# Transformer stack with layernorm, attention, ternary MLP and gated cumulative sum

A Trainium2 kernel in raw Bass, and a series of changes to it. Each change is traced through the code, then its result is given.

The kernel runs as a series of stages over an activation `X` kept in SBUF, each with one instruction stream per engine, ordered by explicit semaphore counts. Many matrix operands are split into a high and a low part, so that `product` can combine matmuls of both in PSUM. `attention` loops over groups with `Fori`: the tensor engine makes scores, the scalar engine exponentiates them into a ring of `NE` buffers, the tensor engine multiplies by V, and the vector engine stages the sums that the sync engine stores. `ternary_mlp` covers the expert dimension in four quarters of 16 steps, where `up_gate` fills PSUM, the scalar and vector engines form `hid`, `hh` and `hl`, and `down` accumulates into `ps_y`. Several counters open above zero, so that the first waits in a loop pass without a special case.

## The inputs

The reference program's inputs, by name, type and shape:

~~~text
L0_attn_x: float32 [1, 2048, 512]
L0_attn_wq: float32 [512, 512]
L0_attn_wk: float32 [512, 128]
L0_attn_wv: float32 [512, 128]
L0_attn_wo: float32 [512, 512]
L0_ffn_W_up: float32 [2048, 512]
L0_ffn_W_gate: float32 [2048, 512]
L0_ffn_W_down: float32 [512, 2048]
L1_attn_Wq: float32 [512, 512]
L1_attn_bq: float32 [512]
L1_attn_Wk: float32 [512, 512]
L1_attn_bk: float32 [512]
L1_attn_Wv: float32 [512, 512]
L1_attn_bv: float32 [512]
L1_attn_Wg: float32 [512, 512]
L1_attn_bg: float32 [512]
L1_ffn_Wa: float32 [512, 1536]
L1_ffn_Wp: float32 [512, 512]
L1_ffn_w_std: float32 [16]
L1_ffn_w_rec: float32 [16]
~~~

## The kernel

This version passes the check below. Parts that the changes do not touch are left out, as marked.

~~~python
from contextlib import ExitStack
import numpy as np
import concourse.bass as bass
from concourse import mybir
F32 = mybir.dt.float32
F32R = mybir.dt.float32r
BF16 = mybir.dt.bfloat16
ALU = mybir.AluOpType
ACT = mybir.ActivationFunctionType
AX = mybir.AxisListType
P = 128
TOK = 2048
DIM = 512
KT = DIM // P
EXPERT = 2048
QT = TOK // P
CH = 512
NCH = TOK // CH
TPC = CH // P
NEG = -3.0e38
LN_EPS = 1e-5
QUANT_EPS = 1e-8
THRESHOLD = 0.1
# ... lines 24 to 26 left out
def chunk(c):
    return slice(c * CH, (c + 1) * CH)
# ... lines 29 to 81 left out
def reused(nc, keep, sems, name):
    if name not in sems:
        sems[name] = keep.enter_context(nc.semaphore(name))
    return sems[name]
LN_SEMS = ("mean", "centred", "squared", "var", "root", "inverse", "scaled", "high", "low")
def project0(nc, keep, A, X, xh, xl, ones_mean, eps, D):
    with ExitStack() as ctx:
        def sb(n, shape, dt=F32):
            return ctx.enter_context(nc.sbuf_tensor(f"p0_{n}", shape, dt))
        def psum(n, shape):
            return ctx.enter_context(nc.psum_tensor(f"p0_{n}", shape, F32))
        def sem(n):
            return keep.enter_context(nc.semaphore(f"p0_{n}"))
        COLS = QK0 + P
        PIECE = 1024
        NO = 3
# ... lines 98 to 113 left out
        S = {n: sem(n) for n in LN_SEMS}
# ... lines 115 to 184 left out
        def _(pool):
            for b in range(2):
                last = pool.memset(v_sb[b][:, :, :, 16:32], 1.0)
            last.then_inc(v_ones, 1)
            for n in range(len(tiles)):
                pool.wait_ge(high_done, n + 1)
                pool.tensor_tensor(ol[n % NO][:, :], rot[n % 2][:, :], oh[n % NO][:, :].bitcast(F32),
                                   ALU.subtract).then_inc(low_done, 1)
        @block.tensor
        def _(pe):
            L = [layernorm_steps(c, X, xh, xl, xc, sq, std, rstd, mean, var, ones_mean, eps, S) for c in range(NCH)]
# ... lines 196 to 224 left out
        def _(act):
            L = [layernorm_steps(c, X, xh, xl, xc, sq, std, rstd, mean, var, ones_mean, eps, S) for c in range(NCH)]
# ... lines 227 to 243 left out
            for k in range(KT):
                act.wait_ge(w_in[k], 16)
                act.activation(wh[:, k, :], w_raw[k % 2][:, :], ACT.Copy).then_inc(w_high, 1)
                if k == 0:
                    L[0]["root"](act)
# ... lines 249 to 272 left out
        def _(dve):
            L = [layernorm_steps(c, X, xh, xl, xc, sq, std, rstd, mean, var, ones_mean, eps, S) for c in range(NCH)]
            def rotate(c, p):
# ... lines 276 to 294 left out
                for i, (q, op) in enumerate(outs):
                    m = 5 * c + 2 * p + i
                    if m >= 2:
                        dve.wait_ge(low_done, m - 1)
                    dve.tensor_tensor(rot[m % 2][:, :], prod[:, q, :], prod[:, q + 1, :], op).then_inc(rotated, 1)
            L[0]["centre"](dve)
            for k in range(KT):
                dve.wait_ge(w_high, k + 1)
                dve.tensor_tensor(wl[:, k, :], w_raw[k % 2][:, :], wh[:, k, :].bitcast(F32), ALU.subtract)\
                    .then_inc(w_low, 1)
# ... lines 305 to 308 left out
            dve.wait_ge(sign_in, 16)
            dve.wait_ge(v_ones, 1)
            for c in range(NCH):
                more = c + 1 < NCH
# ... lines 313 to 322 left out
                if c >= 2:
                    dve.wait_ge(v_out[c % 2], 16)
                dve.tensor_copy(v_sb[c % 2][:, :, :, 0:16],
                                ps_v[:, :, :].rearrange("p t (j d) -> p j t d", j=8)).then_inc(v_staged, 1)
            dve.wait_ge(summed, n_pieces)
            dve.tensor_reduce(A["abs_sums"][:, :], parts[:, :, :], AX.X, ALU.add).then_inc(sums_done, 1)
PASS2_STEPS = [(c, t) for c in range(NCH) for t in range(TPC * (c + 1))]
PASS1_STEPS = [(i, kc) for i in range(QT) for kc in range(i // TPC + 1)]
STEPS = len(PASS2_STEPS)
EARLY_TILES = QT - TPC
EARLY_STEP = sum(i // TPC + 1 for i in range(EARLY_TILES)) - 1
FLIP_EARLY = EARLY_STEP + 3
FLIP_LATE = 2
LATE_CHUNK_STEP = PASS2_STEPS.index((NCH - 1, 0))
def attention(nc, keep, sems, name, cfg, q_d, k_d, v_d, o_d, m_d, neg_ident, band, block_ident, block_band):
    HG, KH, VH, DH, VW, SCALE = (cfg[k] for k in ("HG", "KH", "VH", "DH", "VW", "SCALE"))
    GROUPS = cfg["GROUPS"]
    PAIRS = HG // 2
    KC = 3 * DH
    CT = P // HG
    UNITS = STEPS * PAIRS
    ENTRIES = STEPS * HG + 2
    FIRST = STEPS * HG + 1
    NB = 3
    NE = 4
    EXP0, PV0, STAGED0, DMA0 = 2, 4, 1, 16
    LOADS = 5 * 16
    with ExitStack() as ctx:
        def sb(n, shape, dt=F32):
            return ctx.enter_context(nc.sbuf_tensor(f"{name}_{n}", shape, dt))
        def psum(n, shape):
            return ctx.enter_context(nc.psum_tensor(f"{name}_{n}", shape, F32))
        def sem(n):
            return reused(nc, keep, sems, f"attn_{n}")
# ... lines 357 to 379 left out
        rows_in = [sem(f"rows_in{i}") for i in range(2)]
        scores2 = sem("scores2")
        exp_done = sem("exp_done")
        pv_done = sem("pv_done")
        staged = sem("staged")
        stored = [sem(f"stored{i}") for i in range(2)]
        sp_passed, dve_passed = sem("sp_passed"), sem("dve_passed")
        block = ctx.enter_context(nc.Block())
        def first_col(c, t):
            return max(0, t - TPC * c) * P
        def bank1(entry, first=False):
            if entry >= NB or first:
                return entry % NB if not first else (entry + ENTRIES) % NB, entry - NB
            return entry, max(e for e in range(ENTRIES) if e % NB == entry) - ENTRIES
        def over_slots(eng, slot):
            turns = (GROUPS - 2) // 3
            with eng.Fori(0, turns) as turn:
                for s in range(3):
                    slot(turn, s)
            for s in range(2):
                slot(turns, s, last=s == 1, loads=False)
        @block.sync
        def _(sp):
# ... lines 403 to 414 left out
            def put_rows(g, set_, early, use):
                n = 0 if early else 1
                cols = slice(0, EARLY_TILES * P) if early else slice(EARLY_TILES * P, TOK)
                sp.wait_ge(taken1, use + 1)
                sp.sem_inc(sp_passed, 1)
                if not isinstance(use, int):
                    sp.wait_ge(rows_in[n], g * 16 + DMA0)
                    sp.sem_inc(sp_passed, 1)
                for part in range(2):
                    sp.dma_start(m_d[n][part], rows[early][part][:, :].bitcast(F32)).then_inc(rows_out[n], 16)
                sp.wait_ge(rows_out[n], g * 32 + (32 + DMA0))
                sp.sem_inc(sp_passed, 1)
                sp.dma_start(q_st[set_][96:98, :, cols].bitcast(F32),
                             m_d[n].rearrange("s (h i) q -> s h (i q)", h=HG)).then_inc(rows_in[n], 16)
            def store(g, c):
                b = c % 2
                sp.wait_ge(staged, g * NCH + (c + 1 + STAGED0))
                sp.sem_inc(sp_passed, 1)
                sp.dma_start(o_d[g, :, c * CH:(c + 1) * CH], o_sb[b][:, :]).then_inc(stored[b], 16)
            for counter in (*rows_in, *rows_out, *stored):
                sp.sem_inc(counter, DMA0)
            for s in range(2):
                sp.wait_ge(blank, s + 1)
                load(0, s, s)
            put_rows(0, 0, True, STEPS * HG)
            sp.wait_ge(blank, 3)
            def slot(turn, s, last=False, loads=True):
                g, set_ = turn * 3 + s, s % 3
                if loads:
                    sp.wait_ge(pv_done, g * STEPS + PV0)
                    sp.sem_inc(sp_passed, 1)
                    load(turn, s + 2, (s + 2) % 3)
                put_rows(g, set_, False, g * ENTRIES + (FIRST + (0 if last else FLIP_LATE * HG)))
                for c in range(NCH - 1):
                    store(g, c)
                if not last:
                    put_rows(g + 1, (s + 1) % 3, True, g * ENTRIES + (FIRST + (FLIP_EARLY + 1) * HG + 1))
                store(g, NCH - 1)
            over_slots(sp, slot)
            for b in range(2):
                sp.wait_ge(stored[b], 16 * NCH // 2 * GROUPS + DMA0)
        @block.gpsimd
        def _(pool):
            for s in range(3):
                for st in (q_st[s], k_st[s]):
                    pool.memset(st[(96 if KC == 96 else 0):P].bitcast(F32), 0.0).then_inc(cleared, 1)
                pool.wait_ge(cleared, 2 * (s + 1))
                pool.memset(k_st[s][96:98].bitcast(F32), 1.0).then_inc(blank, 1)
                pool.wait_ge(blank, s + 1)
        @block.scalar
        def _(act):
            act.sem_inc(exp_done, EXP0)
            def slot(turn, s, last=False, loads=True):
                g = turn * 3 + s
                unit = 0
                for n, (c, t) in enumerate(PASS2_STEPS):
                    off = first_col(c, t)
                    for pair in range(PAIRS):
                        act.wait_ge(scores2, g * UNITS + unit + 1)
                        if pair == 0:
                            act.wait_ge(pv_done, g * STEPS + n + 1 - NE // PAIRS + PV0)
                        act.activation(ex[unit % NE][:, :, off:CH], ps_s[unit % 2][:, :, off:CH], ACT.Exp,
                                       scale=SCALE).then_inc(exp_done, 1)
                        unit += 1
            over_slots(act, slot)
        @block.tensor
        def _(pe):
            pe.sem_inc(pv_done, PV0)
            def max_scores(base, entry, set_, i, kc, h, first=False):
                w = min(CH, (i + 1) * P - kc * CH)
                bank, before = bank1(entry, first)
                if not first or base + before >= 0:
                    pe.wait_ge(taken1, base + (before + 1))
                pe.matmul(ps_1[bank][:, 0:w], q_st[set_][0:96, h, i * P:(i + 1) * P],
                          k_st[set_][0:96, h % KH, kc * CH:kc * CH + w], start=True, stop=True)\
                    .then_inc(scores1, 1)
            def flip(base, entry, count, early, first=False):
# ... lines 492 to 494 left out
                bank, before = bank1(entry, first)
                pe.wait_ge(taken1, base + (before + 1))
                pe.matmul(ps_1[bank][0:k, 0:P], m[:, :, :].rearrange("p h i -> p (h i)"),
                          neg_ident[:, :], start=True, stop=True).then_inc(scores1, 1)
            def times_v(g, set_, n, par):
                c, t = PASS2_STEPS[n]
                off = first_col(c, t)
                pe.wait_ge(exp_done, g * UNITS + (n + 1) * PAIRS + EXP0)
                if t == 0:
                    pe.wait_ge(staged, g * NCH + (c + STAGED0))
                for h in range(HG):
                    mm = pe.matmul(ps_o[h * CT:h * CT + VW, off:CH], v_st[set_][:, h % VH, t, :],
                                   ex[(n * PAIRS + h // 2) % NE][:, h % 2, off:CH],
                                   start=t == 0, stop=t == TPC * c + TPC - 1)
                mm.then_inc(pv_done, 1)
            pe.wait_ge(landed[0], LOADS)
# ... lines 511 to 514 left out
            def slot(turn, s, last=False, loads=True):
                g, set_, nxt = turn * 3 + s, s, (s + 1) % 3
                base, entry = g * ENTRIES + FIRST, 0
                if not last:
                    pe.wait_ge(landed[nxt], (turn + (s + 1) // 3) * LOADS + LOADS)
                for n, (c, t) in enumerate(PASS2_STEPS):
                    heads1 = [] if last else list(range(HG))
                    if n == 0:
                        pe.wait_ge(rows_in[0], g * 16 + (16 + DMA0))
                    if n == LATE_CHUNK_STEP:
                        pe.wait_ge(rows_in[1], g * 16 + (16 + DMA0))
                    off = first_col(c, t)
                    for pair in range(PAIRS):
                        unit = n * PAIRS + pair
                        pe.wait_ge(exp_done, g * UNITS + (unit - 1) + EXP0)
                        for h in range(2):
                            mm = pe.matmul(ps_s[unit % 2][:, h, off:CH], k_st[set_][:, (2 * pair + h) % KH, t * P:(t + 1) * P],
# ... lines 532 to 549 left out
                        flip(base, entry, g * 2 + 3, True)
                        entry += 1
                times_v(g, set_, STEPS - 1, NCH - 1)
            over_slots(pe, slot)
        @block.vector
        def _(dve):
            dve.sem_inc(staged, STAGED0)
            dve.memset(mx_part[:, :, :, :], NEG).then_inc(part_init, 1)
            dve.wait_ge(part_init, 1)
            def maxima(base, entry, i, kc, first=False):
                w = min(CH, (i + 1) * P - kc * CH)
                for h in range(HG):
                    dve.wait_ge(scores1, base + (entry + h + 1))
# ... lines 563 to 576 left out
            def take_rows(base, entry, g, early, first=False):
                n = 0 if early else 1
                high, low = rows[early]
                bank = ps_1[bank1(entry, first)[0]][0:high.shape[0], 0:P]
                dve.wait_ge(scores1, base + (entry + 1))
                if not isinstance(g, int) or g > 0 or not early:
                    dve.wait_ge(rows_out[n], g * 32 + DMA0)
                dve.tensor_copy(high[:, :], bank).then_inc(row_high, 1)
                dve.wait_ge(row_high, g * 2 + (n + 1))
                dve.tensor_tensor(low[:, :], bank, high[:, :].bitcast(F32), ALU.subtract).then_inc(taken1, 1)
            def stage(g, c):
                dve.wait_ge(pv_done, g * STEPS + sum(cc <= c for cc, _ in PASS2_STEPS) + PV0)
                dve.wait_ge(stored[c % 2], g * (16 * NCH // 2) + (16 * (c // 2) + DMA0))
                dve.tensor_copy(o_sb[c % 2][:, :], ps_o[:, :]).then_inc(staged, 1)
            for n, (i, kc) in enumerate(PASS1_STEPS):
                maxima(FIRST, n * HG - FIRST, i, kc, True)
                if n == EARLY_STEP:
                    whole_max(FIRST, (n + 1) * HG - FIRST, True)
            whole_max(FIRST, -1, False)
# ... lines 596 to 617 left out
def ternary_mlp(nc, keep, A, X, xh, xl, ones, D):
    with ExitStack() as ctx:
        def sb(n, shape, dt=F32):
            return ctx.enter_context(nc.sbuf_tensor(f"mlp_{n}", shape, dt))
        def psum(n, shape):
            return ctx.enter_context(nc.psum_tensor(f"mlp_{n}", shape, F32))
        def sem(n):
            return keep.enter_context(nc.semaphore(f"mlp_{n}"))
        QUARTERS, ET = 4, EXPERT // P // 4
        STEPS_Q = NCH * ET
# ... lines 628 to 653 left out
        LEAD = 2
        MAT_Q = 3
        block = ctx.enter_context(nc.Block())
        @block.sync
        def _(sp):
            views = [D["wup"].rearrange("(k p) e -> p k e", p=P), D["wgate"].rearrange("(k p) e -> p k e", p=P)]
            def load(q, done):
                for i in range(3):
                    sp.wait_ge(quantised, done + i)
                    sp.sem_inc(passed_sp, 1)
                    src = views[i][:, :, bass.ds(q * CH, CH)] if i < 2 else \
                        D["wdown"][bass.ds(q * CH, CH), :].rearrange("(e p) d -> p e d", p=P)
                    sp.dma_start(raw[i][:, :, :], src).then_inc(raw_in[i], 16)
            for i in range(3):
                src = views[i][:, :, 0:CH] if i < 2 else D["wdown"][0:CH, :].rearrange("(e p) d -> p e d", p=P)
                sp.dma_start(raw[i][:, :, :], src).then_inc(raw_in[i], 16)
            with sp.Fori(0, QUARTERS // 2) as it:
                load(it * 2 + 1, it * (2 * MAT_Q) + 1)
                load(it * -2 + 2, it * (2 * MAT_Q) + (MAT_Q + 1))
        @block.tensor
        def _(pe):
            pe.matmul(ps_y[:, 0, 0:3], ones[:, :], A["abs_sums"][:, :], start=True, stop=True).then_inc(scale_sum, 1)
            pe.sem_inc(down_done, LEAD)
            pe.wait_ge(scale, 4)
            def up_gate(q, b, c, e):
                n = c * ET + e
                cols = slice(e * P, (e + 1) * P)
                for i, (bank, free, done) in enumerate(((ps_u, silu_done, up_done), (ps_g, hid_done, gate_done))):
                    pe.wait_ge(free, q * STEPS_Q + (n - 1 + LEAD))
                    for k in range(KT):
                        pe.matmul(bank[n % 2][:, :], w[b][i][:, k, cols], xh[:, k, chunk(c)], start=k == 0, stop=False)
                        mm = pe.matmul(bank[n % 2][:, :], w[b][i][:, k, cols], xl[:, k, chunk(c)],
                                       start=False, stop=k == KT - 1)
                    mm.then_inc(done, 1)
            def down(q, b, c, e):
                n = c * ET + e
                pe.wait_ge(low_done, q * STEPS_Q + (n + 1 + LEAD))
                if e == 0:
                    pe.wait_ge(y_taken, q * NCH + (c + LEAD))
                for m in range(KT):
                    cols = slice(m * P, (m + 1) * P)
                    pe.matmul(ps_y[:, m, :], w[b][2][:, e, cols], hh[n % 2][:, :], start=e == 0, stop=False)
                    mm = pe.matmul(ps_y[:, m, :], w[b][2][:, e, cols], hl[n % 2][:, :], start=False, stop=e == ET - 1)
                mm.then_inc(down_done, 1)
            with pe.Fori(0, QUARTERS // 2) as it:
                for b in range(2):
                    q = it * 2 + b
                    pe.wait_ge(quantised, q * MAT_Q + MAT_Q)
                    steps = [(c, e) for c in range(NCH) for e in range(ET)]
                    for n, (c, e) in enumerate(steps):
                        up_gate(q, b, c, e)
                        if n > 0:
                            down(q, b, *steps[n - 1])
                    down(q, b, *steps[-1])
        @block.scalar
        def _(act):
            act.sem_inc(silu_done, LEAD)
            act.wait_ge(scale, 4)
            with act.Fori(0, QUARTERS // 2) as it:
                for b in range(2):
                    q = it * 2 + b
                    for n in range(STEPS_Q):
                        done = q * STEPS_Q + (n + 1)
                        act.wait_ge(up_done, done)
                        act.wait_ge(hid_done, q * STEPS_Q + (n - 1 + LEAD))
                        act.activation(act_up[n % 2][:, :], ps_u[n % 2][:, :], ACT.Silu, scale=s[:, 0:1])\
                            .then_inc(silu_done, 1)
                        act.wait_ge(hid_done, done + LEAD)
                        act.wait_ge(down_done, q * STEPS_Q + (n - 1 + LEAD))
                        act.activation(hh[n % 2][:, :], hid[n % 2][:, :], ACT.Copy).then_inc(high_done, 1)
        @block.vector
        def _(dve):
            for counter in (hid_done, low_done, y_taken):
                dve.sem_inc(counter, LEAD)
            dve.wait_ge(scale_sum, 1)
            dve.tensor_scalar(s[:, :], ps_y[:, 0, 0:3], 1.0 / (EXPERT * DIM), QUANT_EPS, ALU.mult, ALU.add)\
                .then_inc(scale, 1)
            dve.wait_ge(scale, 1)
            dve.tensor_scalar(half[:, :], s[:, :], 0.5, None, ALU.mult).then_inc(scale, 1)
            dve.tensor_scalar(nhalf[:, :], s[:, :], -0.5, None, ALU.mult).then_inc(scale, 1)
            dve.tensor_tensor(out_scale[:, :], s[:, 1:2], s[:, 2:3], ALU.mult).then_inc(scale, 1)
            dve.wait_ge(scale, 4)
            def quantise(b, i, loads, before):
                dve.wait_ge(raw_in[i], loads)
                if not isinstance(before, int) or before > 0:
                    dve.wait_ge(quantised, before)
                dve.tensor_scalar(shift[:, :, :], raw[i][:, :, :], half[:, i:i + 1], -1.0, ALU.is_gt, ALU.add)\
                    .then_inc(shifted, 1)
                dve.wait_ge(shifted, before + 1)
                dve.scalar_tensor_tensor(out=w[b][i][:, :, :], in0=raw[i][:, :, :], scalar=nhalf[:, i:i + 1],
                                         in1=shift[:, :, :], op0=ALU.is_ge, op1=ALU.add).then_inc(quantised, 1)
            def add_chunk(q, c):
                dve.wait_ge(down_done, q * STEPS_Q + ((c + 1) * ET + LEAD))
                for m in range(KT):
                    last = dve.scalar_tensor_tensor(out=X[:, m, chunk(c)], in0=ps_y[:, m, :], scalar=out_scale[:, 0:1],
                                                    in1=X[:, m, chunk(c)], op0=ALU.mult, op1=ALU.add)
                last.then_inc(y_taken, 1)
            for i in range(3):
                quantise(0, i, 16, i)
            with dve.Fori(0, QUARTERS // 2) as it:
                for b in range(2):
                    q = it * 2 + b
                    for n in range(STEPS_Q):
                        c, e = n // ET, n % ET
                        done = q * STEPS_Q + (n + 1)
                        dve.wait_ge(silu_done, done + LEAD)
                        dve.wait_ge(gate_done, done)
                        dve.wait_ge(low_done, q * STEPS_Q + (n + LEAD))
                        dve.tensor_tensor(hid[n % 2][:, :], ps_g[n % 2][:, :], act_up[n % 2][:, :], ALU.mult)\
                            .then_inc(hid_done, 1)
                        dve.wait_ge(high_done, done)
                        dve.tensor_tensor(hl[n % 2][:, :], hid[n % 2][:, :], hh[n % 2][:, :].bitcast(F32),
                                          ALU.subtract).then_inc(low_done, 1)
                        if e == 0 and c > 0:
                            add_chunk(q, c - 1)
                        if e == 2 and c < 3:
                            quantise(1 - b, c, q * 16 + 32, q * MAT_Q + (MAT_Q + c))
                    add_chunk(q, NCH - 1)
def reciprocals(nc, keep, sems, name, heads, rows, o_d, z_d):
    with ExitStack() as ctx:
        per = P // heads
        n = TOK // per
        z = ctx.enter_context(nc.sbuf_tensor(f"{name}_z", [P, n], F32))
        zr = ctx.enter_context(nc.sbuf_tensor(f"{name}_zr", [P, n], F32))
# ... lines 778 to 780 left out
        def _(sp):
            src = o_d.rearrange("g (i r) (c n) -> (g i) r c n", r=rows, c=per)[:, rows // 2]
            sp.dma_start(z[:, :], src).then_inc(z_in, 16)
            sp.wait_ge(inverse, 1)
            sp.dma_start(z_d.rearrange("h (c n) -> (h c) n", c=per), zr[:, :]).then_inc(z_out, 16)
            sp.wait_ge(z_out, 16)
        @block.vector
        def _(dve):
            dve.wait_ge(z_in, 16)
            dve.reciprocal(zr[:, :], z[:, :]).then_inc(inverse, 1)
def project_out(nc, keep, sems, name, heads, rows, X, o_d, z_d, w_d, y_d):
    with ExitStack() as ctx:
        def sb(n, shape, dt=F32):
            return ctx.enter_context(nc.sbuf_tensor(f"{name}_{n}", shape, dt))
        def sem(n):
            return reused(nc, keep, sems, f"out_{n}")
        HT = heads // KT
# ... lines 798 to 803 left out
        ps = ctx.enter_context(nc.psum_tensor(f"{name}_ps", [P, 2, KT, CH], F32))
# ... lines 805 to 812 left out
        def _(sp):
            sp.dma_start(w_raw[:, :, :], w_d.rearrange("(k p) n -> p k n", p=P)).then_inc(w_in, 16)
            heads_v = o_d.rearrange("g (i r) n -> (g i) r n", r=rows)
            for c in range(NCH):
                if c >= 2:
                    sp.wait_ge(low_done, c - 1)
                for k in range(KT):
                    sp.dma_start(o[c % 2][:, k, :], heads_v[k * HT:(k + 1) * HT, 0:rows // 2, chunk(c)])\
                        .then_inc(o_in[c], 16)
                    sp.dma_start(z[c % 2][:, k, :], z_d[k * HT:(k + 1) * HT, chunk(c)].unsqueeze(1)
                                 .to_broadcast([HT, P // HT, CH])).then_inc(o_in[c], 16)
            if y_d is not None:
                for c in range(NCH):
                    sp.wait_ge(added, c + 1)
                    sp.dma_start(y_d.rearrange("(k p) n -> p k n", p=P)[:, :, chunk(c)], X[:, :, chunk(c)])\
                        .then_inc(stored, 16)
                sp.wait_ge(stored, 16 * NCH)
        @block.scalar
        def _(act):
            act.wait_ge(w_in, 16)
            act.activation(wh[:, :, :], w_raw[:, :, :], ACT.Copy).then_inc(w_high, 1)
            for c in range(NCH):
                act.wait_ge(normed, c + 1)
                if c >= 2:
                    act.wait_ge(y_done, c - 1)
                act.activation(oh[c % 2][:, :, :], o[c % 2][:, :, :], ACT.Copy).then_inc(high_done, 1)
        @block.vector
        def _(dve):
            def add(c):
                dve.wait_ge(y_done, c + 1)
                dve.tensor_tensor(X[:, :, chunk(c)], X[:, :, chunk(c)], ps[:, c % 2, :, :], ALU.add).then_inc(added, 1)
            dve.wait_ge(w_high, 1)
            dve.tensor_tensor(wl[:, :, :], w_raw[:, :, :], wh[:, :, :].bitcast(F32), ALU.subtract).then_inc(w_low, 1)
            for c in range(NCH):
                dve.wait_ge(o_in[c], 16 * 2 * KT)
                dve.tensor_tensor(o[c % 2][:, :, :], o[c % 2][:, :, :], z[c % 2][:, :, :], ALU.mult).then_inc(normed, 1)
                dve.wait_ge(high_done, c + 1)
                dve.tensor_tensor(ol[c % 2][:, :, :], o[c % 2][:, :, :], oh[c % 2][:, :, :].bitcast(F32),
                                  ALU.subtract).then_inc(low_done, 1)
                if c > 0:
                    add(c - 1)
            add(NCH - 1)
        @block.tensor
        def _(pe):
            pe.wait_ge(w_low, 1)
            for c in range(NCH):
                pe.wait_ge(low_done, c + 1)
                if c >= 2:
                    pe.wait_ge(added, c - 1)
                for m in range(KT):
                    cols = slice(m * P, (m + 1) * P)
                    mm = product(pe, ps[:, c % 2, m, :], lambda k: wh[:, k, cols], lambda k: wl[:, k, cols],
                                 lambda k: oh[c % 2][:, k, :], lambda k: ol[c % 2][:, k, :])
                mm.then_inc(y_done, 1)
def gated_cumsum(nc, keep, X, xh, xl, ones_mean, eps, D):
    with ExitStack() as ctx:
        def sb(n, shape, dt=F32):
            return ctx.enter_context(nc.sbuf_tensor(f"gc_{n}", shape, dt))
        def psum(n, shape):
            return ctx.enter_context(nc.psum_tensor(f"gc_{n}", shape, F32))
        def sem(n):
            return keep.enter_context(nc.semaphore(f"gc_{n}"))
        MAPS = 4
        NB = 6
# ... lines 877 to 891 left out
        S = {n: sem(n) for n in LN_SEMS}
# ... lines 893 to 904 left out
        def _(sp):
            sp.dma_start(bias[:, :, :], D["bias"]).then_inc(bias_in, 16)
            for n in range(MAPS * KT):
                if n > 0:
                    sp.wait_ge(w_low, n)
                i, k = n // KT, n % KT
                sp.dma_start(w_raw[:, :], D["wl1"][i, k * P:(k + 1) * P, :]).then_inc(w_in, 16)
        @block.tensor
        def _(pe):
            L = [layernorm_steps(c, X, xh, xl, xc, sq, std, rstd, mean, var, ones_mean, eps, S) for c in range(NCH)]
            def freed(i):
                n, j = (i - NB) // MAPS, (i - NB) % MAPS
                if i >= NB:
                    pe.wait_ge((key_done, kv_done, qg_done, gate_done)[j], n + 1)
            L[0]["mean"](pe)
            L[0]["var"](pe)
            for n, (c, m) in enumerate(units):
                if m == 0:
                    if c + 1 < NCH:
                        L[c + 1]["mean"](pe)
                    pe.wait_ge(S["low"], c + 1)
                cols = slice(m * P, (m + 1) * P)
                for j in range(MAPS):
                    freed(n * MAPS + j)
                    if n == 0:
                        pe.wait_ge(w_low, (j + 1) * KT)
                    product(pe, bank[(n * MAPS + j) % NB][:, :], lambda k: wh[:, j, k, cols],
                            lambda k: wl[:, j, k, cols], lambda k: xh[:, k, chunk(c)],
                            lambda k: xl[:, k, chunk(c)]).then_inc(mapped, 1)
                if m == 1 and c + 1 < NCH:
                    L[c + 1]["var"](pe)
        @block.scalar
        def _(act):
            L = [layernorm_steps(c, X, xh, xl, xc, sq, std, rstd, mean, var, ones_mean, eps, S) for c in range(NCH)]
            for n in range(MAPS * KT):
                if n == 2:
                    L[0]["square"](act)
                if n == 6:
                    L[0]["root"](act)
                if n == 10:
                    L[0]["high"](act)
                act.wait_ge(w_in, 16 * (n + 1))
                act.activation(wh[:, n // KT, n % KT, :], w_raw[:, :], ACT.Copy).then_inc(w_high, 1)
            act.wait_ge(bias_in, 16)
            for n, (c, m) in enumerate(units):
                more = c + 1 < NCH
                if m == 0 and more:
                    L[c + 1]["square"](act)
                act.wait_ge(mapped, MAPS * n + 1)
                if n > 0:
                    act.wait_ge(kv_done, n)
                act.activation(key[:, :], bank[(n * MAPS) % NB][:, :], ACT.Identity, bias=bias[:, 0, m:m + 1])\
                    .then_inc(key_done, 1)
                act.wait_ge(mapped, MAPS * n + 4)
                if n > 0:
                    act.wait_ge(qg_done, n)
                act.activation(gate[:, :], bank[(n * MAPS + 3) % NB][:, :], ACT.Sigmoid, bias=bias[:, 3, m:m + 1])\
                    .then_inc(gate_done, 1)
                if m == 2 and more:
                    L[c + 1]["root"](act)
                    L[c + 1]["high"](act)
        @block.vector
        def _(dve):
            L = [layernorm_steps(c, X, xh, xl, xc, sq, std, rstd, mean, var, ones_mean, eps, S) for c in range(NCH)]
            dve.memset(all_one[:, :], 1.0).then_inc(ready, 1)
            dve.memset(carry[:, :], 0.0).then_inc(ready, 1)
            for n in range(MAPS * KT):
# ... lines 972 to 975 left out
                if n == 10:
                    L[0]["low"](dve)
                dve.wait_ge(w_high, n + 1)
                dve.tensor_tensor(wl[:, n // KT, n % KT, :], w_raw[:, :], wh[:, n // KT, n % KT, :].bitcast(F32),
                                  ALU.subtract).then_inc(w_low, 1)
# ... lines 981 to 1007 left out
        def _(pool):
            for n, (c, m) in enumerate(units):
                pool.wait_ge(scanned, n + 1)
                pool.wait_ge(qg_done, n + 1)
                if n > 0:
                    pool.wait_ge(added, n)
                pool.tensor_tensor(z[:, :], state[:, :], qg[:, :], ALU.mult).then_inc(z_done, 1)
                pool.wait_ge(z_done, n + 1)
                pool.tensor_tensor(X[:, m, chunk(c)], X[:, m, chunk(c)], z[:, :], ALU.add).then_inc(added, 1)
def project1(nc, keep, used, xh, xl, D):
    with ExitStack() as ctx:
        def sb(n, shape, dt=F32):
            return ctx.enter_context(nc.sbuf_tensor(f"p1_{n}", shape, dt))
        def psum(n, shape):
            return ctx.enter_context(nc.psum_tensor(f"p1_{n}", shape, F32))
        def sem(n):
            return keep.enter_context(nc.semaphore(f"p1_{n}"))
        H, DH, TAIL = 16, 32, 8
        NO, NB = 3, 4
# ... lines 1027 to 1053 left out
        tiles = [(i, m, c) for i in range(2) for m in range(KT) for c in range(NCH)]
        @block.sync
        def _(sp):
            for s in used.values():
                sp.sem_clear(s)
            sp.dma_start(gains[:, :, :], D["gains"].unsqueeze(0).to_broadcast([P, 2, H])).then_inc(gains_in, 16)
            for i in range(3):
                sp.dma_start(w[i][:, :, :], D["wa"].rearrange("(k p) n -> p k n", p=P)[:, :, i * DIM:(i + 1) * DIM])\
                    .then_inc(w_in[i], 16)
            for n, (i, m, c) in enumerate(tiles):
                b = n % NO
                sp.wait_ge(low_done, n + 1)
                for s, t in enumerate((oh[b], ol[b])):
                    sp.dma_start((D["q1"], D["k1"])[i][4 * m:4 * m + 4, s, :, chunk(c)], t[:, :].bitcast(F32))\
                        .then_inc(out_done[b], 16)
            vd = D["v1"].rearrange("g p (h t w) -> p g h t w", h=2, t=QT)
            for t in range(QT):
                sp.wait_ge(v_staged, t + 1)
                for h in range(2):
                    sp.dma_start(vd[:, :, h, t, :], v_sb[t % 2][:, h:H:2, :]).then_inc(v_out[t % 2], 16)
            for b in range(NO):
                sp.wait_ge(out_done[b], 32 * sum(n % NO == b for n in range(len(tiles))))
            for b in range(2):
                sp.wait_ge(v_out[b], 32 * QT // 2)
        @block.gpsimd
        def _(pool):
            for b in range(2):
                last = pool.memset(v_sb[b][:, :, DH:2 * DH], 1.0)
            last.then_inc(v_ones, 1)
        @block.scalar
        def _(act):
            act.wait_ge(prep, 1)
            act.activation(roots[:, :, :], clipped[:, :, :], ACT.Sqrt).then_inc(rooted, 1)
            for i in range(3):
                act.wait_ge(*((tails, 6) if i < 2 else (w_in[2], 16)))
                act.activation(wh[i][:, :, :], w[i][:, :, :], ACT.Copy).then_inc(w_high, 1)
            for n in range(len(tiles)):
                act.wait_ge(mapped, n + 1)
                if n >= NO:
                    act.wait_ge(out_done[n % NO], 32 * (n // NO))
                act.activation(oh[n % NO][:, :], bank[n % NB][:, :], ACT.Copy).then_inc(high_done, 1)
        @block.vector
        def _(dve):
# ... lines 1097 to 1107 left out
            for i in range(2):
                dve.wait_ge(w_in[i], 16)
                dve.tensor_tensor(w[i][:, :, :], w[i][:, :, :], col[:, :, :].rearrange("p h d -> p (h d)").unsqueeze(1)
                                  .to_broadcast([P, KT, DIM]), ALU.mult).then_inc(scaled, 1)
            dve.wait_ge(scaled, 2)
            tail = [w[i][:, :, :].rearrange("p k (h d) -> p k h d", h=H)[:, :, :, DH - TAIL:DH] for i in range(2)]
            for j, (i, mask) in enumerate(((0, stay), (1, swap), (1, stay), (0, swap))):
                dve.tensor_tensor(tmp[j][:, :, :, :], tail[i], mask[:, :].unsqueeze(1).unsqueeze(3)
                                  .to_broadcast([P, KT, H, TAIL]), ALU.mult).then_inc(tails, 1)
            dve.wait_ge(tails, 4)
            for i in range(2):
                dve.tensor_tensor(tail[i], tmp[2 * i][:, :, :, :], tmp[2 * i + 1][:, :, :, :], ALU.add)\
                    .then_inc(tails, 1)
            for i in range(3):
                dve.wait_ge(w_high, i + 1)
                dve.tensor_tensor(wl[i][:, :, :], w[i][:, :, :], wh[i][:, :, :].bitcast(F32), ALU.subtract)\
                    .then_inc(w_low, 1)
            for n in range(len(tiles)):
                dve.wait_ge(high_done, n + 1)
                dve.tensor_tensor(ol[n % NO][:, :], bank[n % NB][:, :], oh[n % NO][:, :].bitcast(F32),
                                  ALU.subtract).then_inc(low_done, 1)
            dve.wait_ge(v_ones, 1)
            for t in range(QT):
                dve.wait_ge(v_mapped, t + 1)
                if t >= 2:
                    dve.wait_ge(v_out[t % 2], 32 * (t // 2))
                dve.tensor_copy(v_sb[t % 2][:, :, 0:DH], v_bank[t % 2][:, :].rearrange("p (h d) -> p h d", h=H))\
                    .then_inc(v_staged, 1)
        @block.tensor
        def _(pe):
            for n, (i, m, c) in enumerate(tiles):
                if n % (KT * NCH) == 0:
                    pe.wait_ge(w_low, i + 1)
                if n >= NB:
                    pe.wait_ge(low_done, n - NB + 1)
                cols = slice(m * P, (m + 1) * P)
                product(pe, bank[n % NB][:, :], lambda k: wh[i][:, k, cols], lambda k: wl[i][:, k, cols],
                        lambda k: xh[:, k, chunk(c)], lambda k: xl[:, k, chunk(c)]).then_inc(mapped, 1)
            pe.wait_ge(w_low, 3)
            for t in range(QT):
                if t >= 2:
                    pe.wait_ge(v_staged, t - 1)
                cols = slice(t * P, (t + 1) * P)
                product(pe, v_bank[t % 2][:, :], lambda k: xh[:, k, cols], lambda k: xl[:, k, cols],
                        lambda k: wh[2][:, k, :], lambda k: wl[2][:, k, :]).then_inc(v_mapped, 1)
def build(nc, D):
    def scratch(name, shape):
        D[name] = nc.dram_tensor(name, shape, F32, kind="Internal").ap()
    for n, cfg in enumerate((ATTN0, ATTN1)):
        G, HG = cfg["GROUPS"], cfg["HG"]
# ... lines 1158 to 1164 left out
    with ExitStack() as keep, ExitStack() as ctx:
        def sb(n, shape, dt=F32):
            return ctx.enter_context(nc.sbuf_tensor(n, shape, dt))
        X = sb("X", [P, KT, TOK])
# ... lines 1169 to 1172 left out
        A = {"abs_sums": sb("abs_sums", [P, 3])}
        filled, shaped, shaped2, shaped3, shaped4 = (
            keep.enter_context(nc.semaphore(n)) for n in ("filled", "shaped", "shaped2", "shaped3", "shaped4"))
# ... lines 1176 to 1178 left out
            def _(dve):
                dve.memset(ones_mean[:, :], 1.0 / DIM)
                dve.memset(ones[:, :], 1.0)
                dve.memset(eps[:, :], LN_EPS)
            @block.gpsimd
            def _(pool):
                pool.memset(neg_ident[:, :], 0.0)
                pool.memset(block_ident[:, :], 0.0)
                pool.memset(block_band[:, :], 0.0)
                pool.memset(band[:, :], 0.0).then_inc(filled, 1)
                pool.wait_ge(filled, 1)
                pool.affine_select(out=neg_ident[:, :], in_=neg_ident[:, :], compare_op=ALU.not_equal, fill=-1.0,
                                   base=0, pattern=[[1, P]], channel_multiplier=-1).then_inc(shaped, 1)
                pool.affine_select(out=band[:, CH - P:CH], in_=band[:, CH - P:CH], compare_op=ALU.is_ge, fill=NEG,
                                   base=0, pattern=[[-1, P]], channel_multiplier=1).then_inc(shaped2, 1)
                pool.affine_select(out=block_ident[:, :], in_=block_ident[:, :], compare_op=ALU.not_equal, fill=1.0,
                                   base=0, pattern=[[1, P]], channel_multiplier=-1).then_inc(shaped3, 1)
                pool.affine_select(out=block_band[:, :], in_=block_band[:, :], compare_op=ALU.is_ge, fill=-1e30,
                                   base=0, pattern=[[1, P]], channel_multiplier=-1).then_inc(shaped4, 1)
        with ExitStack() as inner:
            xh = inner.enter_context(nc.sbuf_tensor("xh0", [P, KT, TOK], F32R))
            xl = inner.enter_context(nc.sbuf_tensor("xl0", [P, KT, TOK], F32R))
# ... lines 1201 to 1205 left out
        with ExitStack() as inner:
            xh = inner.enter_context(nc.sbuf_tensor("xh1", [P, KT, TOK], F32R))
            xl = inner.enter_context(nc.sbuf_tensor("xl1", [P, KT, TOK], F32R))
# ... lines 1209 to 1213 left out
def rope_tables():
# ... lines 1215 to 1217 left out
    return np.ascontiguousarray(np.tile(table, (P // 8, 1, 1)))
def kernel(**inputs):
# ... lines 1220 to 1250 left out
    D = {n[3:]: nc.dram_tensor(n, v.shape, mybir.dt.from_np(v.dtype), kind="ExternalInput").ap()
         for n, v in arrays.items()}
    D["out"] = nc.dram_tensor("out_0", (DIM, TOK), F32, kind="ExternalOutput").ap()
# ... lines 1254 to 1257 left out
~~~

## The check

Each version is built for the chip and then run in the instruction-level simulator with its race detector on. The run must end, and the outputs must be finite and agree with the reference within bounds. A version can fail by a data race (a PSUM bank conflict among them), a semaphore race, a deadlock, NaN or inf, wrong values, a read of memory that it has not written, or a refusal by the build. The simulator fills memory that was never written with NaN and refuses most reads of bytes that still belong to an earlier tile.

## Change 1, to the kernel above

~~~diff
--- before.py
+++ after.py
@@ -735,8 +735,7 @@
             dve.wait_ge(scale, 4)
             def quantise(b, i, loads, before):
                 dve.wait_ge(raw_in[i], loads)
-                if not isinstance(before, int) or before > 0:
-                    dve.wait_ge(quantised, before)
+                dve.wait_ge(quantised, before)
                 dve.tensor_scalar(shift[:, :, :], raw[i][:, :, :], half[:, i:i + 1], -1.0, ALU.is_gt, ALU.add)\
                     .then_inc(shifted, 1)
                 dve.wait_ge(shifted, before + 1)
@@ -758,7 +757,7 @@
                         done = q * STEPS_Q + (n + 1)
                         dve.wait_ge(silu_done, done + LEAD)
                         dve.wait_ge(gate_done, done)
-                        dve.wait_ge(low_done, q * STEPS_Q + (n + LEAD))
+                        dve.wait_ge(low_done, q * STEPS_Q + n)
                         dve.tensor_tensor(hid[n % 2][:, :], ps_g[n % 2][:, :], act_up[n % 2][:, :], ALU.mult)\
                             .then_inc(hid_done, 1)
                         dve.wait_ge(high_done, done)
~~~

The change makes `quantise` wait on `quantised` for every value of `before`, zero included, and takes `LEAD` out of the vector engine's wait on `low_done` ahead of the write to `hid`. Two things are to be checked: whether every read of `hid[n % 2]` from step n-2 precedes its overwrite, and whether the first `quantise` call can pass its wait on `quantised`.

With `LEAD = 2` and `STEPS_Q` = 16, let N be `q * STEPS_Q + n`. `low_done` opens at 2 and gains one per `hl` write, so waiting for N covers steps 0 to N-3. Step N-2 has two readers of `hid[n % 2]`. The scalar copy into `hh` ends before the vector engine passes `dve.wait_ge(high_done, done)` within step N-2. The other reader is the subtraction into `hl`. Step N also waits on `gate_done` for N+1, supplied by `up_gate` of step N. The tensor stream places `down` of step N-2 ahead of it, across quarters too, and that `down` waits for `low_done` at N-1 plus `LEAD`. The TensorE page of the Trainium skill has matmuls complete in program order, so the subtraction has ended before the overwrite.

The first call is `quantise(0, 0, 16, 0)`, and a counter at 0 satisfies a wait for 0. The next two ask for 1 and 2, the increments of the calls before them. In the loop `before` is at least `MAT_Q` = 3, where the wait already stood.

Verdict: it passes the check.

Result: the version passed the check.

## Change 2, on top of change 1

~~~diff
--- before.py
+++ after.py
@@ -723,8 +723,7 @@
                         act.activation(hh[n % 2][:, :], hid[n % 2][:, :], ACT.Copy).then_inc(high_done, 1)
         @block.vector
         def _(dve):
-            for counter in (hid_done, low_done, y_taken):
-                dve.sem_inc(counter, LEAD)
+            dve.sem_inc(hid_done, LEAD)
             dve.wait_ge(scale_sum, 1)
             dve.tensor_scalar(s[:, :], ps_y[:, 0, 0:3], 1.0 / (EXPERT * DIM), QUANT_EPS, ALU.mult, ALU.add)\
                 .then_inc(scale, 1)
~~~

The change replaces the vector engine's opening loop, which added `LEAD` to `hid_done`, `low_done` and `y_taken`, with one increment of `hid_done`. Two things are to be checked: whether `low_done` reaches the count for which `down` waits at each step, and whether `y_taken` reaches the count for which `down` waits at the start of each chunk.

`LEAD` is 2. With no opening increment, `low_done` counts `hl` subtractions alone. `down` for step 0 waits for `q * STEPS_Q + (n + 1 + LEAD)` = 3, so it needs the subtractions of steps 0, 1 and 2. The tensor stream runs `up_gate` 0, `up_gate` 1, `down` 0, `up_gate` 2. Since `silu_done`, `hid_done` and `down_done` still open at 2, steps 0 and 1 go through on the scalar and vector engines, leaving `up_done` 2, `silu_done` 4 and `low_done` 2.

The tensor engine then stands in `down` 0 with 2 of 3. The vector engine in step 2 waits on `silu_done` for `done + LEAD` = 5 and has 4. The scalar engine in step 2 waits on `up_done` for 3 and has 2, and the third increment belongs to `up_gate` 2, behind `down` 0. The circle is closed.

`y_taken` is short too: chunk 0 asks for 2, while the first `add_chunk` needs chunk 0's four `down` steps. In `down` the `low_done` wait comes first, so the stream parks there.

Verdict: it deadlocks.

Result: the version deadlocked.

~~~text
DeadlockException: Deadlock detected!
simulate(): machine quiescent with 5 timeline(s) still parked — deadlock:
  Core 0: DVE waits for ACT, ACT waits for PE, PE waits for DVE.
  The program has branches, so an instruction said to be still to come may never run.
  Core 0: DVE is stuck at I-2563 (EventSemaphore, just before kernel.py:760): mlp_silu_done (Sem153) is 4 and must be >= 5. ACT I-2239 (Activation, kernel.py:719) adds 1 on each pass of its loop, and ACT is stuck in that loop at I-2256; 31 more instructions would add to it.
  Core 0: ACT is stuck at I-2256 (EventSemaphore, just before kernel.py:719): mlp_up_done (Sem151) is 2 and must be >= 3. PE I-1257 (Matmult, kernel.py:685) adds 1 on each pass of its loop, and PE is stuck in that loop at I-23824; 31 more instructions would add to it.
[cut]
~~~

## Change 3, on top of change 1

~~~diff
--- before.py
+++ after.py
@@ -345,7 +345,7 @@
     FIRST = STEPS * HG + 1
     NB = 3
     NE = 4
-    EXP0, PV0, STAGED0, DMA0 = 2, 4, 1, 16
+    EXP0, PV0 = 1, 3
     LOADS = 5 * 16
     with ExitStack() as ctx:
         def sb(n, shape, dt=F32):
@@ -418,21 +418,19 @@
                 sp.wait_ge(taken1, use + 1)
                 sp.sem_inc(sp_passed, 1)
                 if not isinstance(use, int):
-                    sp.wait_ge(rows_in[n], g * 16 + DMA0)
+                    sp.wait_ge(rows_in[n], g * 16)
                     sp.sem_inc(sp_passed, 1)
                 for part in range(2):
                     sp.dma_start(m_d[n][part], rows[early][part][:, :].bitcast(F32)).then_inc(rows_out[n], 16)
-                sp.wait_ge(rows_out[n], g * 32 + (32 + DMA0))
+                sp.wait_ge(rows_out[n], g * 32 + 32)
                 sp.sem_inc(sp_passed, 1)
                 sp.dma_start(q_st[set_][96:98, :, cols].bitcast(F32),
                              m_d[n].rearrange("s (h i) q -> s h (i q)", h=HG)).then_inc(rows_in[n], 16)
             def store(g, c):
                 b = c % 2
-                sp.wait_ge(staged, g * NCH + (c + 1 + STAGED0))
+                sp.wait_ge(staged, g * NCH + (c + 1))
                 sp.sem_inc(sp_passed, 1)
                 sp.dma_start(o_d[g, :, c * CH:(c + 1) * CH], o_sb[b][:, :]).then_inc(stored[b], 16)
-            for counter in (*rows_in, *rows_out, *stored):
-                sp.sem_inc(counter, DMA0)
             for s in range(2):
                 sp.wait_ge(blank, s + 1)
                 load(0, s, s)
@@ -452,7 +450,7 @@
                 store(g, NCH - 1)
             over_slots(sp, slot)
             for b in range(2):
-                sp.wait_ge(stored[b], 16 * NCH // 2 * GROUPS + DMA0)
+                sp.wait_ge(stored[b], 16 * NCH // 2 * GROUPS)
         @block.gpsimd
         def _(pool):
             for s in range(3):
@@ -501,7 +499,7 @@
                 off = first_col(c, t)
                 pe.wait_ge(exp_done, g * UNITS + (n + 1) * PAIRS + EXP0)
                 if t == 0:
-                    pe.wait_ge(staged, g * NCH + (c + STAGED0))
+                    pe.wait_ge(staged, g * NCH + c)
                 for h in range(HG):
                     mm = pe.matmul(ps_o[h * CT:h * CT + VW, off:CH], v_st[set_][:, h % VH, t, :],
                                    ex[(n * PAIRS + h // 2) % NE][:, h % 2, off:CH],
@@ -520,9 +518,9 @@
                 for n, (c, t) in enumerate(PASS2_STEPS):
                     heads1 = [] if last else list(range(HG))
                     if n == 0:
-                        pe.wait_ge(rows_in[0], g * 16 + (16 + DMA0))
+                        pe.wait_ge(rows_in[0], g * 16 + 16)
                     if n == LATE_CHUNK_STEP:
-                        pe.wait_ge(rows_in[1], g * 16 + (16 + DMA0))
+                        pe.wait_ge(rows_in[1], g * 16 + 16)
                     off = first_col(c, t)
                     for pair in range(PAIRS):
                         unit = n * PAIRS + pair
@@ -553,7 +551,6 @@
             over_slots(pe, slot)
         @block.vector
         def _(dve):
-            dve.sem_inc(staged, STAGED0)
             dve.memset(mx_part[:, :, :, :], NEG).then_inc(part_init, 1)
             dve.wait_ge(part_init, 1)
             def maxima(base, entry, i, kc, first=False):
@@ -580,13 +577,13 @@
                 bank = ps_1[bank1(entry, first)[0]][0:high.shape[0], 0:P]
                 dve.wait_ge(scores1, base + (entry + 1))
                 if not isinstance(g, int) or g > 0 or not early:
-                    dve.wait_ge(rows_out[n], g * 32 + DMA0)
+                    dve.wait_ge(rows_out[n], g * 32)
                 dve.tensor_copy(high[:, :], bank).then_inc(row_high, 1)
                 dve.wait_ge(row_high, g * 2 + (n + 1))
                 dve.tensor_tensor(low[:, :], bank, high[:, :].bitcast(F32), ALU.subtract).then_inc(taken1, 1)
             def stage(g, c):
                 dve.wait_ge(pv_done, g * STEPS + sum(cc <= c for cc, _ in PASS2_STEPS) + PV0)
-                dve.wait_ge(stored[c % 2], g * (16 * NCH // 2) + (16 * (c // 2) + DMA0))
+                dve.wait_ge(stored[c % 2], g * (16 * NCH // 2) + 16 * (c // 2))
                 dve.tensor_copy(o_sb[c % 2][:, :], ps_o[:, :]).then_inc(staged, 1)
             for n, (i, kc) in enumerate(PASS1_STEPS):
                 maxima(FIRST, n * HG - FIRST, i, kc, True)
@@ -687,9 +684,9 @@
                     mm.then_inc(done, 1)
             def down(q, b, c, e):
                 n = c * ET + e
-                pe.wait_ge(low_done, q * STEPS_Q + (n + 1 + LEAD))
+                pe.wait_ge(low_done, q * STEPS_Q + (n + 1))
                 if e == 0:
-                    pe.wait_ge(y_taken, q * NCH + (c + LEAD))
+                    pe.wait_ge(y_taken, q * NCH + c)
                 for m in range(KT):
                     cols = slice(m * P, (m + 1) * P)
                     pe.matmul(ps_y[:, m, :], w[b][2][:, e, cols], hh[n % 2][:, :], start=e == 0, stop=False)
@@ -723,8 +720,7 @@
                         act.activation(hh[n % 2][:, :], hid[n % 2][:, :], ACT.Copy).then_inc(high_done, 1)
         @block.vector
         def _(dve):
-            for counter in (hid_done, low_done, y_taken):
-                dve.sem_inc(counter, LEAD)
+            dve.sem_inc(hid_done, LEAD)
             dve.wait_ge(scale_sum, 1)
             dve.tensor_scalar(s[:, :], ps_y[:, 0, 0:3], 1.0 / (EXPERT * DIM), QUANT_EPS, ALU.mult, ALU.add)\
                 .then_inc(scale, 1)
~~~

The change removes the opening increments of `staged`, `stored`, `rows_in`, `rows_out`, `low_done` and `y_taken` with the matching wait offsets, and lowers `EXP0` and `PV0` by one. Two things are to be checked: whether every wait on those six counters asks for what their remaining increments supply, and whether the earliest waits on `exp_done` and `pv_done` ask for no count below zero.

`stage` adds one to `staged`: `times_v` asks `g * NCH + c`, the chunks already staged, and `store` one more. Each `store` adds 16 to `stored[b]`, two per group, so `stage` asks 32g plus `16 * (c // 2)`, the earlier stores from that buffer, and the last wait asks the total. `put_rows` adds 16 to `rows_in[n]` and 32 to `rows_out[n]`: `g * 16` and `g * 32` stand for g earlier calls, `g * 16 + 16` and `g * 32 + 32` for the current one. For MLP step N, `down` asks `low_done` for N+1 and the vector engine asks N, its own finished steps. `y_taken` gains one per `add_chunk`, and `down` asks `q * NCH + c`. Increments and offsets leave together, and each wait has its supply.

`exp_done` opens at 1, and the wait for unit 0 of group 0 asks -1 + 1 = 0. `pv_done` opens at 3, and the first scalar wait asks `1 - NE // PAIRS` + 3. `NE` is 4, so the quotient is at most 4 and the target at least 0.

Verdict: it passes the check.

Result: the version passed the check.

## Change 4, on top of change 3

~~~diff
--- before.py
+++ after.py
@@ -684,9 +684,9 @@
                     mm.then_inc(done, 1)
             def down(q, b, c, e):
                 n = c * ET + e
-                pe.wait_ge(low_done, q * STEPS_Q + (n + 1))
+                pe.wait_ge(low_done, q * STEPS_Q + (n + 1 + LEAD))
                 if e == 0:
-                    pe.wait_ge(y_taken, q * NCH + c)
+                    pe.wait_ge(y_taken, q * NCH + (c + LEAD))
                 for m in range(KT):
                     cols = slice(m * P, (m + 1) * P)
                     pe.matmul(ps_y[:, m, :], w[b][2][:, e, cols], hh[n % 2][:, :], start=e == 0, stop=False)
@@ -720,7 +720,8 @@
                         act.activation(hh[n % 2][:, :], hid[n % 2][:, :], ACT.Copy).then_inc(high_done, 1)
         @block.vector
         def _(dve):
-            dve.sem_inc(hid_done, LEAD)
+            for counter in (hid_done, low_done, y_taken):
+                dve.sem_inc(counter, LEAD)
             dve.wait_ge(scale_sum, 1)
             dve.tensor_scalar(s[:, :], ps_y[:, 0, 0:3], 1.0 / (EXPERT * DIM), QUANT_EPS, ALU.mult, ALU.add)\
                 .then_inc(scale, 1)
~~~

The change adds `LEAD` to `low_done` and `y_taken` at the start of the vector block of `ternary_mlp`, and to the two waits on them in `down`. Two things are to be checked: whether both waits in `down` still stand for the same finished steps and chunks, and whether `hid[n % 2]` is overwritten only after its earlier reads, given the vector engine's wait on `low_done`.

`low_done` and `y_taken` open at 2. The subtraction into `hl` at step N, with N for `q * STEPS_Q + n`, brings `low_done` to N+3, which is what `down` asks through `n + 1 + LEAD`. Each `add_chunk` adds one to `y_taken`, so `q * NCH + (c + LEAD)` stands for all `q * NCH + c` earlier chunks. Both waits name finished work that does not depend on the waiting `down`.

The vector wait `q * STEPS_Q + n` carries no `LEAD`, so it covers subtractions only through step N-3, and the readers of `hid[n % 2]` at step N-2 need another line. The scalar copy into `hh` is covered by `dve.wait_ge(high_done, done)`, passed in step N-2 itself. For the subtraction, step N waits on `gate_done` for N+1, from `up_gate` of step N. `down` of step N-2 precedes it on the tensor stream and waits for `low_done` at N-1 plus 2. Matmuls complete in program order, as the Trainium skill's TensorE page states, so that subtraction has finished before `hid[n % 2]` is rewritten.

Verdict: it passes the check.

Result: the version passed the check.

## Change 5, on top of change 3

~~~diff
--- before.py
+++ after.py
@@ -1052,20 +1052,20 @@
             for s in used.values():
                 sp.sem_clear(s)
             sp.dma_start(gains[:, :, :], D["gains"].unsqueeze(0).to_broadcast([P, 2, H])).then_inc(gains_in, 16)
-            for i in range(3):
+            for i in (2, 0, 1):
                 sp.dma_start(w[i][:, :, :], D["wa"].rearrange("(k p) n -> p k n", p=P)[:, :, i * DIM:(i + 1) * DIM])\
                     .then_inc(w_in[i], 16)
+            vd = D["v1"].rearrange("g p (h t w) -> p g h t w", h=2, t=QT)
+            for t in range(QT):
+                sp.wait_ge(v_staged, t + 1)
+                for h in range(2):
+                    sp.dma_start(vd[:, :, h, t, :], v_sb[t % 2][:, h:H:2, :]).then_inc(v_out[t % 2], 16)
             for n, (i, m, c) in enumerate(tiles):
                 b = n % NO
                 sp.wait_ge(low_done, n + 1)
                 for s, t in enumerate((oh[b], ol[b])):
                     sp.dma_start((D["q1"], D["k1"])[i][4 * m:4 * m + 4, s, :, chunk(c)], t[:, :].bitcast(F32))\
                         .then_inc(out_done[b], 16)
-            vd = D["v1"].rearrange("g p (h t w) -> p g h t w", h=2, t=QT)
-            for t in range(QT):
-                sp.wait_ge(v_staged, t + 1)
-                for h in range(2):
-                    sp.dma_start(vd[:, :, h, t, :], v_sb[t % 2][:, h:H:2, :]).then_inc(v_out[t % 2], 16)
             for b in range(NO):
                 sp.wait_ge(out_done[b], 32 * sum(n % NO == b for n in range(len(tiles))))
             for b in range(2):
@@ -1077,11 +1077,21 @@
             last.then_inc(v_ones, 1)
         @block.scalar
         def _(act):
+            act.wait_ge(w_in[2], 16)
+            act.activation(wh[2][:, :, :], w[2][:, :, :], ACT.Copy).then_inc(w_high, 1)
             act.wait_ge(prep, 1)
             act.activation(roots[:, :, :], clipped[:, :, :], ACT.Sqrt).then_inc(rooted, 1)
-            for i in range(3):
-                act.wait_ge(*((tails, 6) if i < 2 else (w_in[2], 16)))
-                act.activation(wh[i][:, :, :], w[i][:, :, :], ACT.Copy).then_inc(w_high, 1)
+            act.wait_ge(v_ones, 1)
+            for t in range(QT):
+                if t == QT // 2:
+                    act.wait_ge(tails, 6)
+                    for i in range(2):
+                        act.activation(wh[i][:, :, :], w[i][:, :, :], ACT.Copy).then_inc(w_high, 1)
+                act.wait_ge(v_mapped, t + 1)
+                if t >= 2:
+                    act.wait_ge(v_out[t % 2], 32 * (t // 2))
+                act.activation(v_sb[t % 2][:, :, 0:DH], v_bank[t % 2][:, :].rearrange("p (h d) -> p h d", h=H), ACT.Copy)\
+                    .then_inc(v_staged, 1)
             for n in range(len(tiles)):
                 act.wait_ge(mapped, n + 1)
                 if n >= NO:
~~~

In `project1` the change loads `w[2]` first, stores V before the `tiles` outputs, and has the scalar engine convert `wh[2]` first and copy `v_bank` to `v_sb` ahead of its `tiles` loop. Two things are to be checked: whether the waits on `v_mapped`, `high_done` and `low_done` form no cycle across engines, and whether `w_high` at `i + 1` means `wh[i]` is written.

`NB` is 4 and `tiles` has 32 entries. The scalar engine waits for `v_mapped` at 1 before its first V copy, and writes `wh[0]` and `wh[1]` only at `t == QT // 2`, that is t = 8. The tensor engine makes V after all tiles, and its fifth tile waits for `low_done` at 1. The vector engine adds to `low_done` only after three `wl` passes, the second of which waits for `w_high` at 2. That is a circle, but the vector engine enters it only after its first `wl` pass.

The first `w_high` increment now follows `wh[2]`, behind `w_in[2]` alone. The vector engine adds into `tail[0]`, part of `w[0]`, raising `tails` to 5; its last wait on `tails` asked for 4. It then passes `dve.wait_ge(w_high, i + 1)` at 1 and reads `w[0]`. Formerly that count came after the scalar engine's wait for `tails` at 6. Now no semaphore orders the read behind the write, and the VectorE page of the Trainium skill says program order does not suffice. The other input, `wh[0]`, is unwritten too. The first input, `w[0]`, is already a data race.

Verdict: it fails with a data race.

Result: the version failed with a data race.

~~~text
RaceCondition: Single-core race (core 0)
READ(p1_w0) without proper synchronization with prior op WRITE(p1_w0) which is DVE instruction #2311, but this READ is only synchronized with DVE instructions through #2310.
Prior Instruction I-16481 : DVE TensorTensor wait:S[p1_tails]>=4 out=[dt.float32@p1_w0_set+24:[[2048, 128], [32, 64], [1, 8]]] in=[dt.float32@p1_tmp0_set:[[512, 128], [1, 512]], dt.float32@p1_tmp1_set:[[512, 128], [1, 512]]] op=AluOpType.add  update:S[p1_tails]++1
Current Instruction I-16484 : DVE TensorTensor wait:S[p1_w_high]>=1 out=[dt.float32r@p1_wl0_set:[[2048, 128], [1, 2048]]] in=[dt.float32@p1_w0_set:[[2048, 128], [1, 2048]], dt.float32@p1_wh0_set:[[2048, 128], [1, 2048]]] op=AluOpType.subtract  update:S[p1_w_low]++1
~~~
